# A change to a kernel

A Trainium2 kernel in raw Bass. Each change is traced through the code before it is run; then its result is given, and at the end why.

## The inputs

From the reference program:

~~~python
kernel_name = 'mk_vit_tower_d1_tok_img768_r4_a41bc5'
~~~

The reference program's inputs, by name, type and shape:

~~~text
x: float32 [16, 3, 96, 96]
L0_tok_conv_w: float32 [192, 3, 16, 16]
L0_tok_conv_b: float32 [192]
L0_tok_pos_table: float32 [1024, 192]
L0_attn_w_in: float32 [576, 192]
L0_attn_w_out: float32 [192, 192]
L0_ffn_Wg: float32 [128, 192]
L0_ffn_e_bias: float32 [128]
L0_ffn_W_gate_up: float32 [128, 192, 928]
L0_ffn_W_down: float32 [128, 464, 192]
L0_ffn_Wsg: float32 [192, 928]
L0_ffn_Wsu: float32 [192, 928]
L0_ffn_Wsd: float32 [928, 192]
~~~

## The kernel

This version passes the check below. Parts that the changes do not touch are left out, as marked.

~~~python
from contextlib import ExitStack
import numpy as np
import concourse.bass as bass
from concourse import mybir
F32 = mybir.dt.float32
BF16 = mybir.dt.bfloat16
I32 = mybir.dt.int32
U32 = mybir.dt.uint32
ALU = mybir.AluOpType
ACT = mybir.ActivationFunctionType
AX = mybir.AxisListType
RMAX = bass.bass_isa.ReduceOp.max
IMAGES, CHANNELS, SIDE, PATCH = 16, 3, 96, 16
GRID = SIDE // PATCH
SEQ = GRID * GRID
TOKENS = IMAGES * SEQ
PIXELS = CHANNELS * PATCH * PATCH
PIX_CHUNKS = PIXELS // 128
D = 192
HALF = D // 2
TABLE_SIDE = 32
TT = 96
NT = TOKENS // TT
HEADS, HD = 12, 16
HEADS_HALF = HEADS // 2
PAIRS = IMAGES // 2
SLOT = 64
ROW = HEADS * SEQ
REP = 3
GROUPS = HEADS // REP
E, TOPK, CAP, INNER = 128, 6, 192, 464
WIDE = 2 * INNER
DOWN_FULL = 3
DOWN_REST = INNER - DOWN_FULL * 128
KEPT_MAX = TOKENS * TOPK
XROWS = KEPT_MAX + TT
XCOLS = D + 2
ITEMS_MAX = E + KEPT_MAX // (TT + 1)
TABLE = ITEMS_MAX + 5
RING = 4
NOWHERE = 65536.0
ROUTE_SCALE = 2.5
MAGIC = 12582912.0
QMAX = 127.0
TINY = 1e-8
EPS = 1e-5
C_IDENT = 0
C_BEFORE = 128
C_ONES = 256
C_POS = 384
C_COUNT = C_POS + TOKENS
C_HEADK = C_COUNT + TABLE
C_HEADV = C_HEADK + HEADS_HALF * SEQ
C_INDEX = C_HEADV + D
C_END = C_INDEX + 2
def constants():
    c = np.zeros((128, C_END), np.float32)
    c[:, C_IDENT:C_IDENT + 128] = np.eye(128)
    c[:, C_BEFORE:C_BEFORE + 128] = np.triu(np.ones((128, 128)), 1)
    c[:, C_ONES:C_ONES + 128] = 1
    for t in range(TOKENS):
        c[t % SEQ, C_POS + t] = 1
    c[SEQ, C_POS:C_POS + TOKENS] = 1
    c[:, C_COUNT:C_COUNT + TABLE] = np.arange(TABLE)
    for p in range(HALF):
        h = p // HD
        c[p, C_HEADK + h * SEQ:C_HEADK + (h + 1) * SEQ] = 1
    for p in range(REP * SEQ):
        for h in range(HEADS):
            if h % REP == p // SEQ:
                c[p, C_HEADV + h * HD:C_HEADV + (h + 1) * HD] = 1
    c[:, C_INDEX] = np.arange(128)
    c[:, C_INDEX + 1] = np.arange(128) + TOKENS
    return c
def table_steps():
    edges = np.arange(1.0 / TABLE_SIDE, 1.0, 1.0 / TABLE_SIDE, dtype=np.float32)
    at = np.arange(0.0, 1.0 - 1e-6, 1.0 / GRID, dtype=np.float32)
    return [int(v) for v in np.searchsorted(edges, at, side="right")]
def vit_tower(nc, patches, conv_w, conv_b, pos_table, w_in, w_out, w_gate, e_bias,
              w_gate_up, w_down, ws_gate, ws_up, ws_down, consts, out):
    steps = table_steps()
    x_rows = nc.dram_tensor("x_rows", [XROWS, XCOLS], F32).ap()
    sums = nc.dram_tensor("sums", [TOKENS + TT, D], F32).ap()
    with ExitStack() as ctx:
        def sem(name):
            return ctx.enter_context(nc.semaphore(name))
        def keep(name, shape, dt=F32):
            return ctx.enter_context(nc.sbuf_tensor(name, shape, dt))
        cst = keep("cst", [128, C_END])
        ident = cst[:, C_IDENT:C_IDENT + 128]
        before = cst[:, C_BEFORE:C_BEFORE + 128]
# ... lines 92 to 104 left out
        zrow = keep("zrow", [TT, XCOLS])
# ... lines 106 to 109 left out
        ps = ctx.enter_context(nc.psum_tensor("ps", [128, 8, 512], F32))
        def bank_b(i, n):
            return ps[:, i, 0:n // 2].bitcast(BF16)
        with ExitStack() as part:
            def attn(name, shape, dt=F32):
                return part.enter_context(nc.sbuf_tensor(name, shape, dt))
# ... lines 116 to 146 left out
        def moe(name, shape, dt=F32):
            return ctx.enter_context(nc.sbuf_tensor(name, shape, dt))
# ... lines 149 to 165 left out
        ecol = moe("ecol", [128, 16])
# ... lines 167 to 170 left out
        tab = moe("tab", [1, 6, TABLE], I32)
        limit = moe("limit", [TT, TABLE + 1])
        r_gu = moe("r_gu", [HALF, RING, 2 * WIDE])
        r_d = moe("r_d", [128, RING, (DOWN_FULL + 1) * D])
        xt = moe("xt", [TT, XCOLS])
        xT = moe("xT", [HALF, 2, TT])
        silu_g = moe("silu_g", [TT, INNER])
        inner = moe("inner", [TT, INNER])
        innerT = moe("innerT", [128, DOWN_FULL + 1, TT])
        cur = moe("cur", [TT, 2])
        prev = moe("prev", [TT, 1])
        go = moe("go", [TT, 3])
        goal = moe("goal", [TT, 1], I32)
        yrow = moe("yrow", [TT, D])
        sh_g = moe("sh_g", [TT, INNER])
        sh_u = moe("sh_u", [TT, INNER])
        sh_i = moe("sh_i", [TT, INNER])
        sh_iT = moe("sh_iT", [128, DOWN_FULL + 1, TT])
        sh_y = moe("sh_y", [TT, NT, D])
        (WI_S, WI_I, WO_S, WO_I, Z_S, Z_I, Q_S, K_S, V_S, Q_I, K_I, V_I, S_U, S_S, S_I,
         A_S, A_I, C_U, C_S, C_I, Y_U, Y_S, Y_I, R_S, R_I, T0) = range(26)
        def col(i, p=128):
            return sc[0:p, i:i + 1]
        ld_conv, ld_pix, ld_const, ld_pos = sem("ld_conv"), [sem(f"ld_pix{i}") for i in range(2)], sem("ld_const"), sem("ld_pos")
# ... lines 195 to 222 left out
        sh_T_done, sh_T_ready, sh_y_done, sh_y_ready = sem("sh_T_done"), sem("sh_T_ready"), sem("sh_y_done"), sem("sh_y_ready")
        sums_ready, sums_stored = sem("sums_ready"), sem("sums_stored")
        gu_loaded, d_loaded, rest_loaded, weights_ready = sem("gu_loaded"), sem("d_loaded"), sem("rest_loaded"), sem("weights_ready")
        x_loaded, xT_done, xT_ready = sem("x_loaded"), sem("xT_done"), sem("xT_ready")
        g_done, u_done, silu_ready, inner_ready = sem("g_done"), sem("u_done"), sem("silu_ready"), sem("inner_ready")
        iT_done, iT_ready, yy_done, y_ready, y_added = sem("iT_done"), sem("iT_ready"), sem("yy_done"), sem("y_ready"), sem("y_added")
        noted, goal_step, y_taken = sem("noted"), sem("goal_step"), sem("y_taken")
        dve_chain = sem("dve_chain")
        stored = sem("stored")
        block = ctx.enter_context(nc.Block())
        @block.sync
        def _(sp):
            sp.dma_start(cw[:], conv_w).then_inc(ld_conv, 16)
            for i in range(2):
                half = slice(i * TOKENS // 2, (i + 1) * TOKENS // 2)
                sp.dma_start(xp[:, :, half], patches[:, :, half]).then_inc(ld_pix[i], 16)
            sp.dma_start(wi[:], w_in).then_inc(ld_wi, 16)
            sp.dma_start(wo[:], w_out).then_inc(ld_wo, 16)
            for i in range(2):
                part = slice(i * INNER, (i + 1) * INNER)
                sp.dma_start(sh_gu[:, i, :, 0:INNER], ws_gate[:, part].rearrange("(c p) n -> p c n", p=HALF)).then_inc(ld_shared, 16)
                sp.dma_start(sh_gu[:, i, :, INNER:WIDE], ws_up[:, part].rearrange("(c p) n -> p c n", p=HALF)).then_inc(ld_shared, 16)
                full = ws_down[i * INNER:i * INNER + DOWN_FULL * 128, :]
                sp.dma_start(sh_d[:, i, 0:DOWN_FULL, :], full.rearrange("(c p) n -> p c n", p=128)).then_inc(ld_shared, 16)
                sp.dma_start(sh_d[0:DOWN_REST, i, DOWN_FULL, :], ws_down[i * INNER + DOWN_FULL * 128:(i + 1) * INNER, :]).then_inc(ld_shared, 16)
            sp.wait_ge(tables_ready, 1)
            sp.wait_ge(rows_zeroed, 16)
            n_used = sp.value_load(tab[0:1, 4, 1:2], min_val=1, max_val=E)
            with sp.Fori(0, n_used) as i:
                expert = sp.value_load(tab[0:1, 2, bass.ds(i, 1)], min_val=0, max_val=E - 1)
                free_at = sp.value_load(tab[0:1, 3, bass.ds(i, 1)], min_val=1, max_val=ITEMS_MAX + 2)
                sp.wait_ge(yy_done, free_at)
                sp.nop()
                slot = i % RING
                sp.dma_start(r_gu[:, bass.ds(slot, 1), :].rearrange("p a (c n) -> p (a c) n", c=2),
                             w_gate_up[bass.ds(expert, 1)].rearrange("a (c p) n -> p (a c) n", p=HALF)).then_inc(gu_loaded, 16)
                sp.dma_start(r_d[:, bass.ds(slot, 1), 0:DOWN_FULL * D].rearrange("p a (c n) -> p (a c) n", n=D),
                             w_down[bass.ds(expert, 1), 0:DOWN_FULL * 128, :].rearrange("a (c p) n -> p (a c) n", p=128)).then_inc(d_loaded, 16)
                sp.dma_start(r_d[0:DOWN_REST, bass.ds(slot, 1), DOWN_FULL * D:(DOWN_FULL + 1) * D].rearrange("p a n -> p (a n)"),
                             w_down[bass.ds(expert, 1), DOWN_FULL * 128:INNER, :].rearrange("a p n -> p (a n)")).then_inc(rest_loaded, 16)
                sp.wait_ge(d_loaded, 16 * i + 16)
                sp.wait_ge(rest_loaded, 16 * i + 16)
                sp.wait_ge(gu_loaded, 16 * i + 16)
                sp.sem_inc(weights_ready, 1)
            n_items = sp.value_load(tab[0:1, 4, 0:1], min_val=1, max_val=ITEMS_MAX)
            sp.wait_ge(y_added, 16 * n_items + 32)
            sp.dma_start(out, sums[0:TOKENS, :]).then_inc(stored, 16)
            sp.wait_ge(stored, 16)
        @block.gpsimd
        def _(pool):
            pool.memset(am[:], 0.0).then_inc(zeroed, 1)
            pool.memset(magic[:], MAGIC).then_inc(zeroed, 1)
            pool.memset(q_q[:], 0.0).then_inc(zeroed, 1)
            pool.memset(aT[:], 0.0).then_inc(zeroed, 1)
            pool.memset(zrow[:], 0.0).then_inc(zeroed, 1)
            n = [0]
            def all_max(first, width=1):
                n[0] += 1
                pool.wait_ge(amax, n[0])
                pool.partition_all_reduce(gm[:, first:first + width], am[:, first:first + width], 128, RMAX).then_inc(gmax, 1)
            all_max(0)
            all_max(1)
            all_max(2)
            for kc in range(2):
                pool.wait_ge(zT_ready, 2 * kc + 2)
                pool.tensor_copy(z_rep[:, kc, :, :].rearrange("p b (a k) -> p b a k", a=REP),
                                 zT[:, kc, :].rearrange("p (b k) -> p b k", b=IMAGES).unsqueeze(2).to_broadcast([HALF, IMAGES, REP, SEQ])).then_inc(zrep_ready, 1)
            all_max(3, 3)
            all_max(6)
            all_max(7)
            all_max(8)
            all_max(9)
            all_max(10)
            pool.wait_ge(zeroed, 5)
            pool.dma_start(x_rows.rearrange("(a p) c -> p a c", p=TT),
                           zrow[:, :].unsqueeze(1).to_broadcast([TT, XROWS // TT, XCOLS])).then_inc(rows_zeroed, 16)
            pool.dma_start(sums[TOKENS:TOKENS + TT, :], zrow[:, 0:D]).then_inc(y_added, 16)
            def shared_product(n):
                pool.wait_ge(sh_silu, n + 1)
                pool.wait_ge(sh_u_ready, n + 1)
                if n >= 1:
                    pool.wait_ge(sh_T_done, n)
                pool.tensor_tensor(sh_i[:], sh_g[:], sh_u[:], ALU.mult).then_inc(sh_in_ready, 1)
            pool.wait_ge(z2_ready, 1)
            for k in range(TOPK):
                shared_product(k)
                pool.tensor_copy(pairs[:, :, k, 0:D], z2[:, :, :]).then_inc(zcopy_ready, 1)
            pool.wait_ge(rows_zeroed, 16)
            pool.wait_ge(zcopy_ready, TOPK)
            for i in range(NT):
                pool.wait_ge(pairs_ready, i + 1)
                for k in range(TOPK):
                    pool.indirect_dma_start(x_rows[:, :], bass.IndirectOffsetOnAxis(dest_i[:, i, k:k + 1], 0),
                                            pairs[:, i, k, :], None, bounds_check=XROWS - 1, oob_is_err=False).then_inc(scattered, 16)
                shared_product(TOPK + i)
            pool.wait_ge(tables_ready, 1)
            pool.wait_ge(sums_stored, 16)
            n_items = pool.value_load(tab[0:1, 4, 0:1], min_val=1, max_val=ITEMS_MAX)
            end = pool.snap(n_items + 1)
            last_row = pool.to_reg(TOKENS + TT - 1)
            with pool.Fori(0, end) as i:
                pool.wait_ge(y_added, 16 * i + 16)
                pool.wait_ge(y_ready, i + 2)
                pool.sem_inc(y_taken, 1)
                pool.indirect_dma_start(sums[:, :], bass.IndirectOffsetOnAxis(goal[:, 0:1], 0), yrow[:, :], None,
                                        bounds_check=last_row, compute_op=ALU.add).then_inc(y_added, 16)
        @block.scalar
        def _(act):
            act.dma_start(cst[:], consts).then_inc(ld_const, 16)
            for i in range(GRID):
                for a in range(2):
# ... lines 334 to 345 left out
            for i in range(3):
                act.wait_ge(conv_done, i + 1)
                act.activation(h[:, 2 * i:2 * i + 2, :], ps[0:TT, i, 0:2 * D].rearrange("p (a c) -> p a c", a=2), ACT.Copy).then_inc(h_ready, 1)
            act.wait_ge(var_ready, 1)
            act.activation(nrm[:, 1, :], nrm[:, 0, :], ACT.Sqrt).then_inc(std_ready, 1)
# ... lines 351 to 403 left out
            for g in range(4):
                kc, half = g // 2, g % 2
                act.wait_ge(z2T_done, g + 1)
                act.activation(z2T[:, kc, half * 288:(half + 1) * 288], ps[0:HALF, g, 0:288], ACT.Copy).then_inc(z2T_ready, 1)
            for i in range(2):
                n = 4 if i == 0 else 2
                act.wait_ge(logits_done, i + 1)
                act.activation(sig[:, 4 * i:4 * i + n, :], ps[0:TT, 4 + i, 0:n * E].rearrange("p (a c) -> p a c", a=n), ACT.Sigmoid).then_inc(sig_ready, 1)
            for t in range(NT):
                for half in range(2):
                    n = 2 * t + half
                    act.wait_ge(sh_gu_done, 2 * n + 1)
                    if n >= 1:
                        act.wait_ge(sh_in_ready, n)
                    act.activation(sh_g[:], ps[0:TT, 0, 0:INNER], ACT.Silu).then_inc(sh_silu, 1)
                    act.wait_ge(sh_gu_done, 2 * n + 2)
                    act.activation(sh_u[:], ps[0:TT, 1, 0:INNER], ACT.Copy).then_inc(sh_u_ready, 1)
                    act.wait_ge(sh_T_done, n + 1)
                    if n >= 1:
                        act.wait_ge(sh_y_done, n)
                    act.activation(sh_iT[:, 0:DOWN_FULL, :], ps[:, 2, 0:DOWN_FULL * TT].rearrange("p (a c) -> p a c", c=TT), ACT.Copy).then_inc(sh_T_ready, 1)
                    act.activation(sh_iT[0:DOWN_REST, DOWN_FULL, :], ps[0:DOWN_REST, 2, DOWN_FULL * TT:(DOWN_FULL + 1) * TT], ACT.Copy).then_inc(sh_T_ready, 1)
                act.wait_ge(sh_y_done, 2 * t + 2)
                act.activation(sh_y[:, t, :], ps[0:TT, 3, 0:D], ACT.Copy).then_inc(sh_y_ready, 1)
            act.wait_ge(sums_ready, 1)
            act.dma_start(sums[0:TOKENS, :].rearrange("(t p) d -> p t d", p=TT), sh_y[:, :, :]).then_inc(sums_stored, 16)
            act.wait_ge(tables_ready, 1)
            act.wait_ge(scattered, 16 * NT * TOPK)
            n_items = act.value_load(tab[0:1, 4, 0:1], min_val=1, max_val=ITEMS_MAX)
            first_row = act.value_load(tab[0:1, 1, 0:1], min_val=0, max_val=KEPT_MAX)
            act.dma_start(xt[:, :], x_rows[bass.ds(first_row, TT), :]).then_inc(x_loaded, 16)
            act.wait_ge(xT_done, 1)
            act.activation(xT[:, :, :], ps[0:HALF, 4, 0:2 * TT].rearrange("p (a c) -> p a c", a=2), ACT.Copy).then_inc(xT_ready, 1)
            act.sem_inc(silu_ready, 1)
            act.wait_ge(noted, 1)
            with act.Fori(0, n_items + 1) as i:
                next_row = act.value_load(tab[0:1, 1, bass.ds(i + 1, 1)], min_val=0, max_val=KEPT_MAX)
                act.dma_start(xt[:, :], x_rows[bass.ds(next_row, TT), :]).then_inc(x_loaded, 16)
                act.wait_ge(g_done, i + 1)
                act.wait_ge(inner_ready, i + 1)
                act.activation(silu_g[:], ps[0:TT, 0, 0:INNER], ACT.Silu).then_inc(silu_ready, 1)
                act.wait_ge(xT_done, i + 2)
                act.activation(xT[:, :, :], ps[0:HALF, 4, 0:2 * TT].rearrange("p (a c) -> p a c", a=2), ACT.Copy).then_inc(xT_ready, 1)
                act.wait_ge(noted, i + 2)
                act.nop()
        @block.tensor
        def _(pe):
            pe.wait_ge(ld_conv, 16)
            pe.wait_ge(ld_const, 16)
            pe.wait_ge(ld_pos, 16 * (2 * GRID + 1))
            for t in range(NT):
# ... lines 455 to 460 left out
                if t % 2:
                    mm.then_inc(conv_done, 1)
            def turned(src, first_bank, ready, done):
                pe.wait_ge(ready, 1)
                for g in range(4):
                    kc, half = g // 2, g % 2
                    for j in range(3):
                        mm = pe.transpose(ps[0:HALF, first_bank + g, j * TT:(j + 1) * TT],
                                          src[:, 3 * half + j, kc * HALF:(kc + 1) * HALF], ident[0:TT, 0:TT])
                    mm.then_inc(done, 1)
# ... lines 471 to 606 left out
            pe.matmul(ps[0:TT, 7, 0:TABLE], lim_col[:, 0, :], oh[:, 0, :], start=True, stop=False)
            pe.matmul(ps[0:TT, 7, 0:TABLE], lim_col[:, 1, :], oh[:, 1, :], start=False, stop=True).then_inc(table_done, 1)
            for n in range(8, 12):
                shared(n)
            pe.wait_ge(tables_ready, 1)
            pe.wait_ge(sh_T_ready, 24)
            pe.wait_ge(sh_y_ready, NT)
            n_items = pe.value_load(tab[0:1, 4, 0:1], min_val=1, max_val=ITEMS_MAX)
            pe.wait_ge(x_loaded, 16)
            def turn_x():
                for kc in range(2):
                    mm = pe.transpose(ps[0:HALF, 4, kc * TT:(kc + 1) * TT], xt[:, kc * HALF:(kc + 1) * HALF], ident[0:TT, 0:TT])
                mm.then_inc(xT_done, 1)
            turn_x()
            pe.sem_inc(yy_done, 1)
            with pe.Fori(0, n_items + 1) as i:
                order = pe.value_load(tab[0:1, 0, bass.ds(i, 1)], min_val=0, max_val=E - 1)
                slot = order % RING
                gu = r_gu[:, bass.ds(slot, 1), :].rearrange("p a n -> p (a n)")
                pe.wait_ge(weights_ready, order + 1)
                pe.wait_ge(xT_ready, i + 1)
                pe.wait_ge(silu_ready, i + 1)
                for kc in range(2):
                    mm = pe.matmul(ps[0:TT, 0, 0:INNER], xT[:, kc, :], gu[:, kc * WIDE:kc * WIDE + INNER], start=(kc == 0), stop=(kc == 1))
                mm.then_inc(g_done, 1)
                pe.wait_ge(inner_ready, i + 1)
                for j in range(DOWN_FULL):
                    pe.transpose(ps[:, 2, j * TT:(j + 1) * TT], inner[:, j * 128:(j + 1) * 128], ident[0:TT, 0:TT])
                pe.transpose(ps[0:DOWN_REST, 2, DOWN_FULL * TT:(DOWN_FULL + 1) * TT], inner[:, DOWN_FULL * 128:INNER],
                             ident[0:TT, 0:TT]).then_inc(iT_done, 1)
                for kc in range(2):
                    mm = pe.matmul(ps[0:TT, 1, 0:INNER], xT[:, kc, :], gu[:, kc * WIDE + INNER:(kc + 1) * WIDE], start=(kc == 0), stop=(kc == 1))
                mm.then_inc(u_done, 1)
                pe.wait_ge(x_loaded, 16 * i + 32)
                turn_x()
                pe.wait_ge(iT_ready, 2 * i + 2)
                dn = pe.value_load(tab[0:1, 5, bass.ds(i, 1)], min_val=0, max_val=E - 1)
                pe.wait_ge(weights_ready, dn + 1)
                pe.wait_ge(y_ready, i + 1)
                dslot = dn % RING
                wd = r_d[:, bass.ds(dslot, 1), :].rearrange("p a n -> p (a n)")
                for j in range(DOWN_FULL + 1):
                    rows = 128 if j < DOWN_FULL else DOWN_REST
                    mm = pe.matmul(ps[0:TT, 3, 0:D], innerT[0:rows, j, :], wd[0:rows, j * D:(j + 1) * D],
                                   start=(j == 0), stop=(j == DOWN_FULL))
                mm.then_inc(yy_done, 1)
        @block.vector
        def _(dve):
            chain = [0]
            def link(ins):
                chain[0] += 1
                ins.then_inc(dve_chain, 1)
                dve.wait_ge(dve_chain, chain[0])
            scales = [0]
            def scale(first, unit, size, inverse, n):
                scales[0] += 1
                dve.wait_ge(gmax, n)
                if unit is None:
                    link(dve.tensor_scalar(col(T0), gm[:, first:first + 1], TINY, None, ALU.max))
                else:
                    link(dve.tensor_scalar(col(T0), gm[:, first:first + 1], col(unit), TINY, ALU.mult, ALU.max))
                link(dve.tensor_scalar(col(size), col(T0), 1.0 / QMAX, None, ALU.mult))
                link(dve.reciprocal(col(inverse), col(size)))
                if unit is not None:
                    link(dve.tensor_tensor(col(inverse), col(inverse), col(unit), ALU.mult))
            def root(var, std, t1, t2, n):
                dve.wait_ge(std_ready, n)
                link(dve.reciprocal(t1, std))
                link(dve.tensor_tensor(t2, var, t1, ALU.mult))
                link(dve.tensor_tensor(t1, t2, std, ALU.add))
                link(dve.tensor_scalar(t2, t1, 0.5, None, ALU.mult))
                link(dve.reciprocal(t2, t2))
# ... lines 679 to 696 left out
            def layer_norm(dst, ready, n):
                for t in range(NT):
                    ins = dve.bn_stats(stat[:, t, :], h[:, t, :])
                link(ins)
                for t in range(NT):
                    ins = dve.bn_aggr(mv[:, t, :], stat[:, t, :])
                link(ins)
                dve.tensor_scalar(nrm[:, 0, :], mv[:, :, 1], EPS, None, ALU.add).then_inc(var_ready, 1)
                root(nrm[:, 0, :], nrm[:, 1, :], nrm[:, 2, :], nrm[:, 3, :], n)
                for t in range(NT):
                    ins = dve.tensor_scalar(dst[:, t, :], h[:, t, :], mv[:, t, 0:1], nrm[:, 3, t:t + 1], ALU.subtract, ALU.mult)
                ins.then_inc(ready, 1)
# ... lines 709 to 833 left out
            for t in range(NT):
# ... lines 835 to 855 left out
                if t == 0:
# ... lines 857 to 868 left out
                    dve.tensor_copy(lim_col[:, 0, :], ecol[:, 0:1].to_broadcast([128, TT]))
                    dve.tensor_copy(lim_col[:, 1, :], ecol[:, 15:16].to_broadcast([128, TT])).then_inc(hot_ready, 1)
            dve.wait_ge(table_done, 1)
            dve.memset(tab[:, 4, :], 0)
            dve.memset(tab[:, 5, 0:1], 0)
            link(dve.memset(limit[:, 0:1], 0.0))
            dve.tensor_copy(tab[:, 0, :], ps[0:1, 4, 0:TABLE])
            dve.tensor_copy(tab[:, 5, 1:TABLE], ps[0:1, 4, 0:TABLE - 1])
            dve.tensor_copy(tab[:, 1, :], ps[0:1, 5, 0:TABLE])
            dve.tensor_copy(tab[:, 2, :], ps[0:1, 5, 256:256 + TABLE])
            dve.tensor_scalar(tab[:, 3, :], ps[0:1, 4, 256:256 + TABLE], 1.0, None, ALU.add)
            dve.tensor_copy(tab[:, 4, 0:2], ps[0:1, 6, 0:2])
            dve.tensor_copy(limit[:, 1:TABLE + 1], ps[0:TT, 7, 0:TABLE]).then_inc(tables_ready, 1)
            dve.wait_ge(sh_y_ready, NT)
            dve.tensor_tensor(sh_y[:], sh_y[:], h[:], ALU.add).then_inc(sums_ready, 1)
            dve.memset(prev[:], 0.0)
            dve.memset(inner[:], 0.0).then_inc(inner_ready, 1)
            dve.wait_ge(x_loaded, 16)
            dve.tensor_copy(cur[:], xt[:, D:D + 2]).then_inc(noted, 1)
            dve.wait_ge(tables_ready, 1)
            dve.sem_inc(y_ready, 1)
            n_items = dve.value_load(tab[0:1, 4, 0:1], min_val=1, max_val=ITEMS_MAX)
            slot_index = cst[0:TT, C_INDEX:C_INDEX + 1]
            dummy_row = cst[0:TT, C_INDEX + 1:C_INDEX + 2]
            with dve.Fori(0, n_items + 1) as i:
                dve.wait_ge(iT_done, i + 1)
                dve.tensor_copy(innerT[:, 0:DOWN_FULL, :], ps[:, 2, 0:DOWN_FULL * TT].rearrange("p (a c) -> p a c", c=TT)).then_inc(iT_ready, 1)
                dve.tensor_copy(innerT[0:DOWN_REST, DOWN_FULL, :], ps[0:DOWN_REST, 2, DOWN_FULL * TT:(DOWN_FULL + 1) * TT]).then_inc(iT_ready, 1)
                dve.wait_ge(y_added, 16 * i + 16)
                dve.tensor_tensor(go[:, 0:1], slot_index, limit[:, bass.ds(i, 1)], ALU.is_lt).then_inc(goal_step, 1)
                dve.wait_ge(goal_step, 3 * i + 1)
                dve.wait_ge(noted, i + 1)
                dve.tensor_scalar(go[:, 1:2], prev[:], dummy_row, go[:, 0:1], ALU.subtract, ALU.mult).then_inc(goal_step, 1)
                dve.wait_ge(goal_step, 3 * i + 2)
                dve.tensor_tensor(goal[:], go[:, 1:2], dummy_row, ALU.add).then_inc(goal_step, 1)
                dve.wait_ge(u_done, i + 1)
                dve.wait_ge(silu_ready, i + 2)
                dve.scalar_tensor_tensor(inner[:], ps[0:TT, 1, 0:INNER], cur[:, 0:1], silu_g[:], ALU.mult, ALU.mult).then_inc(inner_ready, 1)
                dve.wait_ge(yy_done, i + 2)
                dve.wait_ge(goal_step, 3 * i + 3)
                dve.tensor_copy(yrow[:], ps[0:TT, 3, 0:D]).then_inc(y_ready, 1)
                dve.wait_ge(x_loaded, 16 * i + 32)
                dve.wait_ge(inner_ready, i + 2)
                dve.tensor_copy(prev[:], cur[:, 1:2]).then_inc(dve_chain, 1)
                dve.wait_ge(dve_chain, i + (chain[0] + 1))
                dve.tensor_copy(cur[:], xt[:, D:D + 2]).then_inc(noted, 1)
_NAMES = ["patches", "conv_w", "conv_b", "pos_table", "w_in", "w_out", "w_gate", "e_bias",
          "w_gate_up", "w_down", "ws_gate", "ws_up", "ws_down", "consts"]
def kernel(x, L0_tok_conv_w, L0_tok_conv_b, L0_tok_pos_table, L0_attn_w_in, L0_attn_w_out, L0_ffn_Wg,
           L0_ffn_e_bias, L0_ffn_W_gate_up, L0_ffn_W_down, L0_ffn_Wsg, L0_ffn_Wsu, L0_ffn_Wsd):
    import concourse.bacc as bacc
    from concourse.bass_utils import run_bass_kernel_spmd
    def halves(w):
        return np.ascontiguousarray(np.asarray(w).T.reshape(2, HALF, -1).transpose(1, 0, 2))
    x = np.asarray(x).reshape(IMAGES, CHANNELS, GRID, PATCH, GRID, PATCH).transpose(1, 3, 5, 0, 2, 4)
    values = [
        np.ascontiguousarray(x.reshape(128, PIX_CHUNKS, TOKENS)),
        np.ascontiguousarray(np.asarray(L0_tok_conv_w).reshape(D, PIXELS).T.reshape(128, PIX_CHUNKS, D)),
        np.asarray(L0_tok_conv_b).reshape(1, D),
        np.asarray(L0_tok_pos_table),
        halves(L0_attn_w_in), halves(L0_attn_w_out), halves(L0_ffn_Wg),
        np.asarray(L0_ffn_e_bias), np.asarray(L0_ffn_W_gate_up), np.asarray(L0_ffn_W_down),
        np.asarray(L0_ffn_Wsg), np.asarray(L0_ffn_Wsu), np.asarray(L0_ffn_Wsd), constants(),
    ]
    nc = bacc.Bacc("TRN2", target_bir_lowering=False, num_devices=1)
    arrays, args = {}, []
    for name, a in zip(_NAMES, values):
        arrays[f"in_{name}"] = np.ascontiguousarray(a)
        args.append(nc.dram_tensor(f"in_{name}", a.shape, mybir.dt.from_np(a.dtype), kind="ExternalInput").ap())
    out = nc.dram_tensor("out_h", (IMAGES, SEQ, D), F32, kind="ExternalOutput").ap()
    vit_tower(nc, *args, out.rearrange("a b c -> (a b) c"))
    result = run_bass_kernel_spmd(nc, [arrays], core_ids=[0])
    return result.results[0]["out_h"]
~~~

## The check

Each version is built for the chip and then run in the instruction-level simulator with its race detector on. The run must end, and the outputs must be finite and agree with the reference within bounds. A version can fail by a data race, a semaphore race, a deadlock, NaN or inf, wrong values, a read of memory that it has not written, or a refusal by the build. The simulator fills memory that was never written with NaN and refuses most reads of bytes that still belong to an earlier tile.

## Change 1, to the kernel above

~~~diff
--- before.py
+++ after.py
@@ -36,7 +36,8 @@
 XROWS = KEPT_MAX + TT
 XCOLS = D + 2
 ITEMS_MAX = E + KEPT_MAX // (TT + 1)
-TABLE = ITEMS_MAX + 5
+PASSES_MAX = ITEMS_MAX // 2 + 1
+TABLE = ITEMS_MAX + 7
 RING = 4
 NOWHERE = 65536.0
 ROUTE_SCALE = 2.5
@@ -52,7 +53,7 @@
 C_HEADK = C_COUNT + TABLE
 C_HEADV = C_HEADK + HEADS_HALF * SEQ
 C_INDEX = C_HEADV + D
-C_END = C_INDEX + 2
+C_END = C_INDEX + 3
 def constants():
     c = np.zeros((128, C_END), np.float32)
     c[:, C_IDENT:C_IDENT + 128] = np.eye(128)
@@ -70,7 +71,7 @@
             if h % REP == p // SEQ:
                 c[p, C_HEADV + h * HD:C_HEADV + (h + 1) * HD] = 1
     c[:, C_INDEX] = np.arange(128)
-    c[:, C_INDEX + 1] = np.arange(128) + TOKENS
+    c[:, C_INDEX + 2] = np.arange(128) + TOKENS
     return c
 def table_steps():
     edges = np.arange(1.0 / TABLE_SIDE, 1.0, 1.0 / TABLE_SIDE, dtype=np.float32)
@@ -80,7 +81,7 @@
               w_gate_up, w_down, ws_gate, ws_up, ws_down, consts, out):
     steps = table_steps()
     x_rows = nc.dram_tensor("x_rows", [XROWS, XCOLS], F32).ap()
-    sums = nc.dram_tensor("sums", [TOKENS + TT, D], F32).ap()
+    sums = [nc.dram_tensor(name, [TOKENS + TT, D], F32).ap() for name in ("sums_even", "sums_odd")]
     with ExitStack() as ctx:
         def sem(name):
             return ctx.enter_context(nc.semaphore(name))
@@ -172,16 +173,16 @@
         limit = moe("limit", [TT, TABLE + 1])
         r_gu = moe("r_gu", [HALF, RING, 2 * WIDE])
         r_d = moe("r_d", [128, RING, (DOWN_FULL + 1) * D])
-        xt = moe("xt", [TT, XCOLS])
+        xt = moe("xt", [TT, 2, XCOLS])
         xT = moe("xT", [HALF, 2, TT])
         silu_g = moe("silu_g", [TT, INNER])
         inner = moe("inner", [TT, INNER])
         innerT = moe("innerT", [128, DOWN_FULL + 1, TT])
-        cur = moe("cur", [TT, 2])
-        prev = moe("prev", [TT, 1])
-        go = moe("go", [TT, 3])
-        goal = moe("goal", [TT, 1], I32)
-        yrow = moe("yrow", [TT, D])
+        cur = moe("cur", [TT, 2, 2])
+        go = moe("go", [TT, 2])
+        goal = moe("goal", [TT, 2], I32)
+        yrow = moe("yrow", [TT, 2, D])
+        last = moe("last", [TT, 2, NT, D])
         sh_g = moe("sh_g", [TT, INNER])
         sh_u = moe("sh_u", [TT, INNER])
         sh_i = moe("sh_i", [TT, INNER])
@@ -223,10 +224,15 @@
         sh_T_done, sh_T_ready, sh_y_done, sh_y_ready = sem("sh_T_done"), sem("sh_T_ready"), sem("sh_y_done"), sem("sh_y_ready")
         sums_ready, sums_stored = sem("sums_ready"), sem("sums_stored")
         gu_loaded, d_loaded, rest_loaded, weights_ready = sem("gu_loaded"), sem("d_loaded"), sem("rest_loaded"), sem("weights_ready")
-        x_loaded, xT_done, xT_ready = sem("x_loaded"), sem("xT_done"), sem("xT_ready")
-        g_done, u_done, silu_ready, inner_ready = sem("g_done"), sem("u_done"), sem("silu_ready"), sem("inner_ready")
-        iT_done, iT_ready, yy_done, y_ready, y_added = sem("iT_done"), sem("iT_ready"), sem("yy_done"), sem("y_ready"), sem("y_added")
-        noted, goal_step, y_taken = sem("noted"), sem("goal_step"), sem("y_taken")
+        def both(name):
+            return [sem(name + "_even"), sem(name + "_odd")]
+        first_x, first_xT = sem("first_x"), sem("first_xT")
+        x_loaded, xT_done, xT_ready = both("x_loaded"), both("xT_done"), both("xT_ready")
+        g_done, u_done, silu_ready, inner_ready = both("g_done"), both("u_done"), both("silu_ready"), both("inner_ready")
+        iT_done, iT_ready, y_ready, y_added = both("iT_done"), both("iT_ready"), both("y_ready"), both("y_added")
+        noted, far_ready, goal_ready, y_taken = both("noted"), both("far_ready"), both("goal_ready"), sem("y_taken")
+        yy_done, bank_zeroed = sem("yy_done"), sem("bank_zeroed")
+        last_loaded, last_added = both("last_loaded"), sem("last_added")
         dve_chain = sem("dve_chain")
         stored = sem("stored")
         block = ctx.enter_context(nc.Block())
@@ -253,7 +259,7 @@
                 free_at = sp.value_load(tab[0:1, 3, bass.ds(i, 1)], min_val=1, max_val=ITEMS_MAX + 2)
                 sp.wait_ge(yy_done, free_at)
                 sp.nop()
-                slot = i % RING
+                slot = (i + 1) % RING
                 sp.dma_start(r_gu[:, bass.ds(slot, 1), :].rearrange("p a (c n) -> p (a c) n", c=2),
                              w_gate_up[bass.ds(expert, 1)].rearrange("a (c p) n -> p (a c) n", p=HALF)).then_inc(gu_loaded, 16)
                 sp.dma_start(r_d[:, bass.ds(slot, 1), 0:DOWN_FULL * D].rearrange("p a (c n) -> p (a c) n", n=D),
@@ -264,9 +270,15 @@
                 sp.wait_ge(rest_loaded, 16 * i + 16)
                 sp.wait_ge(gu_loaded, 16 * i + 16)
                 sp.sem_inc(weights_ready, 1)
-            n_items = sp.value_load(tab[0:1, 4, 0:1], min_val=1, max_val=ITEMS_MAX)
-            sp.wait_ge(y_added, 16 * n_items + 32)
-            sp.dma_start(out, sums[0:TOKENS, :]).then_inc(stored, 16)
+            passes = sp.value_load(tab[0:1, 4, 2:3], min_val=1, max_val=PASSES_MAX)
+            for j in range(2):
+                sp.wait_ge(y_added[j], 16 * passes + 16)
+                sp.sem_inc(weights_ready, 1)
+                sp.dma_start(last[:, j, :, :], sums[j][0:TOKENS, :].rearrange("(t p) d -> p t d", p=TT)).then_inc(last_loaded[j], 16)
+            sp.wait_ge(last_added, 1)
+            sp.wait_ge(x_loaded[1], 16 * passes + 16)
+            sp.sem_inc(weights_ready, 1)
+            sp.dma_start(out.rearrange("(t p) d -> p t d", p=TT), last[:, 0, :, :]).then_inc(stored, 16)
             sp.wait_ge(stored, 16)
         @block.gpsimd
         def _(pool):
@@ -296,7 +308,9 @@
             pool.wait_ge(zeroed, 5)
             pool.dma_start(x_rows.rearrange("(a p) c -> p a c", p=TT),
                            zrow[:, :].unsqueeze(1).to_broadcast([TT, XROWS // TT, XCOLS])).then_inc(rows_zeroed, 16)
-            pool.dma_start(sums[TOKENS:TOKENS + TT, :], zrow[:, 0:D]).then_inc(y_added, 16)
+            pool.dma_start(sums[0][TOKENS:TOKENS + TT, :], zrow[:, 0:D]).then_inc(y_added[0], 16)
+            pool.dma_start(sums[1].rearrange("(a p) d -> p a d", p=TT),
+                           zrow[:, 0:D].unsqueeze(1).to_broadcast([TT, NT + 1, D])).then_inc(y_added[1], 16)
             def shared_product(n):
                 pool.wait_ge(sh_silu, n + 1)
                 pool.wait_ge(sh_u_ready, n + 1)
@@ -317,15 +331,18 @@
                 shared_product(TOPK + i)
             pool.wait_ge(tables_ready, 1)
             pool.wait_ge(sums_stored, 16)
-            n_items = pool.value_load(tab[0:1, 4, 0:1], min_val=1, max_val=ITEMS_MAX)
-            end = pool.snap(n_items + 1)
+            passes = pool.value_load(tab[0:1, 4, 2:3], min_val=1, max_val=PASSES_MAX)
             last_row = pool.to_reg(TOKENS + TT - 1)
-            with pool.Fori(0, end) as i:
-                pool.wait_ge(y_added, 16 * i + 16)
-                pool.wait_ge(y_ready, i + 2)
-                pool.sem_inc(y_taken, 1)
-                pool.indirect_dma_start(sums[:, :], bass.IndirectOffsetOnAxis(goal[:, 0:1], 0), yrow[:, :], None,
-                                        bounds_check=last_row, compute_op=ALU.add).then_inc(y_added, 16)
+            with pool.Fori(0, passes) as i:
+                now = pool.snap(i + 1)
+                soon = pool.snap(i + 2)
+                for j in range(2):
+                    q = 1 - j
+                    pool.wait_ge(y_added[q], 16 * now)
+                    pool.wait_ge(y_ready[q], (now, soon)[j])
+                    pool.sem_inc(y_taken, 1)
+                    pool.indirect_dma_start(sums[q][:, :], bass.IndirectOffsetOnAxis(goal[:, q:q + 1], 0), yrow[:, q, :], None,
+                                            bounds_check=last_row, compute_op=ALU.add).then_inc(y_added[q], 16)
         @block.scalar
         def _(act):
             act.dma_start(cst[:], consts).then_inc(ld_const, 16)
@@ -426,26 +443,28 @@
                 act.wait_ge(sh_y_done, 2 * t + 2)
                 act.activation(sh_y[:, t, :], ps[0:TT, 3, 0:D], ACT.Copy).then_inc(sh_y_ready, 1)
             act.wait_ge(sums_ready, 1)
-            act.dma_start(sums[0:TOKENS, :].rearrange("(t p) d -> p t d", p=TT), sh_y[:, :, :]).then_inc(sums_stored, 16)
+            act.dma_start(sums[0][0:TOKENS, :].rearrange("(t p) d -> p t d", p=TT), sh_y[:, :, :]).then_inc(sums_stored, 16)
             act.wait_ge(tables_ready, 1)
             act.wait_ge(scattered, 16 * NT * TOPK)
-            n_items = act.value_load(tab[0:1, 4, 0:1], min_val=1, max_val=ITEMS_MAX)
-            first_row = act.value_load(tab[0:1, 1, 0:1], min_val=0, max_val=KEPT_MAX)
-            act.dma_start(xt[:, :], x_rows[bass.ds(first_row, TT), :]).then_inc(x_loaded, 16)
-            act.wait_ge(xT_done, 1)
-            act.activation(xT[:, :, :], ps[0:HALF, 4, 0:2 * TT].rearrange("p (a c) -> p a c", a=2), ACT.Copy).then_inc(xT_ready, 1)
-            act.sem_inc(silu_ready, 1)
-            act.wait_ge(noted, 1)
-            with act.Fori(0, n_items + 1) as i:
-                next_row = act.value_load(tab[0:1, 1, bass.ds(i + 1, 1)], min_val=0, max_val=KEPT_MAX)
-                act.dma_start(xt[:, :], x_rows[bass.ds(next_row, TT), :]).then_inc(x_loaded, 16)
-                act.wait_ge(g_done, i + 1)
-                act.wait_ge(inner_ready, i + 1)
-                act.activation(silu_g[:], ps[0:TT, 0, 0:INNER], ACT.Silu).then_inc(silu_ready, 1)
-                act.wait_ge(xT_done, i + 2)
-                act.activation(xT[:, :, :], ps[0:HALF, 4, 0:2 * TT].rearrange("p (a c) -> p a c", a=2), ACT.Copy).then_inc(xT_ready, 1)
-                act.wait_ge(noted, i + 2)
-                act.nop()
+            passes = act.value_load(tab[0:1, 4, 2:3], min_val=1, max_val=PASSES_MAX)
+            for j in range(2):
+                row_j = act.value_load(tab[0:1, 1, j:j + 1], min_val=0, max_val=KEPT_MAX)
+                act.dma_start(xt[:, j, :], x_rows[bass.ds(row_j, TT), :]).then_inc((first_x, x_loaded[1])[j], 16)
+            act.wait_ge(first_xT, 1)
+            act.activation(xT[:, :, :], ps[0:HALF, 4, 0:2 * TT].rearrange("p (a c) -> p a c", a=2), ACT.Copy).then_inc(xT_ready[0], 1)
+            act.sem_inc(silu_ready[1], 1)
+            with act.Fori(0, passes) as i:
+                now = act.snap(i + 1)
+                for j in range(2):
+                    next_row = act.value_load(tab[0:1, 1, bass.ds(2 * i + (j + 2), 1)], min_val=0, max_val=KEPT_MAX)
+                    act.wait_ge(g_done[j], now)
+                    act.wait_ge(inner_ready[1 - j], now)
+                    act.activation(silu_g[:], ps[0:TT, 0, 0:INNER], ACT.Silu).then_inc(silu_ready[j], 1)
+                    act.wait_ge(noted[j], now)
+                    act.nop()
+                    act.dma_start(xt[:, j, :], x_rows[bass.ds(next_row, TT), :]).then_inc(x_loaded[j], 16)
+                    act.wait_ge(xT_done[1 - j], now)
+                    act.activation(xT[:, :, :], ps[0:HALF, 4, 0:2 * TT].rearrange("p (a c) -> p a c", a=2), ACT.Copy).then_inc(xT_ready[1 - j], 1)
         @block.tensor
         def _(pe):
             pe.wait_ge(ld_conv, 16)
@@ -611,45 +630,51 @@
             pe.wait_ge(tables_ready, 1)
             pe.wait_ge(sh_T_ready, 24)
             pe.wait_ge(sh_y_ready, NT)
-            n_items = pe.value_load(tab[0:1, 4, 0:1], min_val=1, max_val=ITEMS_MAX)
-            pe.wait_ge(x_loaded, 16)
-            def turn_x():
+            passes = pe.value_load(tab[0:1, 4, 2:3], min_val=1, max_val=PASSES_MAX)
+            def turn_x(j, done):
                 for kc in range(2):
-                    mm = pe.transpose(ps[0:HALF, 4, kc * TT:(kc + 1) * TT], xt[:, kc * HALF:(kc + 1) * HALF], ident[0:TT, 0:TT])
-                mm.then_inc(xT_done, 1)
-            turn_x()
+                    mm = pe.transpose(ps[0:HALF, 4, kc * TT:(kc + 1) * TT], xt[:, j, kc * HALF:(kc + 1) * HALF], ident[0:TT, 0:TT])
+                mm.then_inc(done, 1)
+            pe.wait_ge(first_x, 16)
+            turn_x(0, first_xT)
             pe.sem_inc(yy_done, 1)
-            with pe.Fori(0, n_items + 1) as i:
-                order = pe.value_load(tab[0:1, 0, bass.ds(i, 1)], min_val=0, max_val=E - 1)
-                slot = order % RING
-                gu = r_gu[:, bass.ds(slot, 1), :].rearrange("p a n -> p (a n)")
-                pe.wait_ge(weights_ready, order + 1)
-                pe.wait_ge(xT_ready, i + 1)
-                pe.wait_ge(silu_ready, i + 1)
-                for kc in range(2):
-                    mm = pe.matmul(ps[0:TT, 0, 0:INNER], xT[:, kc, :], gu[:, kc * WIDE:kc * WIDE + INNER], start=(kc == 0), stop=(kc == 1))
-                mm.then_inc(g_done, 1)
-                pe.wait_ge(inner_ready, i + 1)
-                for j in range(DOWN_FULL):
-                    pe.transpose(ps[:, 2, j * TT:(j + 1) * TT], inner[:, j * 128:(j + 1) * 128], ident[0:TT, 0:TT])
-                pe.transpose(ps[0:DOWN_REST, 2, DOWN_FULL * TT:(DOWN_FULL + 1) * TT], inner[:, DOWN_FULL * 128:INNER],
-                             ident[0:TT, 0:TT]).then_inc(iT_done, 1)
-                for kc in range(2):
-                    mm = pe.matmul(ps[0:TT, 1, 0:INNER], xT[:, kc, :], gu[:, kc * WIDE + INNER:(kc + 1) * WIDE], start=(kc == 0), stop=(kc == 1))
-                mm.then_inc(u_done, 1)
-                pe.wait_ge(x_loaded, 16 * i + 32)
-                turn_x()
-                pe.wait_ge(iT_ready, 2 * i + 2)
-                dn = pe.value_load(tab[0:1, 5, bass.ds(i, 1)], min_val=0, max_val=E - 1)
-                pe.wait_ge(weights_ready, dn + 1)
-                pe.wait_ge(y_ready, i + 1)
-                dslot = dn % RING
-                wd = r_d[:, bass.ds(dslot, 1), :].rearrange("p a n -> p (a n)")
-                for j in range(DOWN_FULL + 1):
-                    rows = 128 if j < DOWN_FULL else DOWN_REST
-                    mm = pe.matmul(ps[0:TT, 3, 0:D], innerT[0:rows, j, :], wd[0:rows, j * D:(j + 1) * D],
-                                   start=(j == 0), stop=(j == DOWN_FULL))
-                mm.then_inc(yy_done, 1)
+            pe.wait_ge(bank_zeroed, 1)
+            with pe.Fori(0, passes) as i:
+                now = pe.snap(i + 1)
+                x_now = pe.snap(16 * now)
+                order = [None, None]
+                for j in range(2):
+                    q = 1 - j
+                    order[j] = pe.value_load(tab[0:1, 0, bass.ds(2 * i + j, 1)], min_val=0, max_val=E)
+                    gu = r_gu[:, bass.ds(order[j] % RING, 1), :].rearrange("p a n -> p (a n)")
+                    pe.wait_ge(weights_ready, order[j])
+                    pe.wait_ge(xT_ready[j], now)
+                    pe.wait_ge(silu_ready[q], now)
+                    for kc in range(2):
+                        mm = pe.matmul(ps[0:TT, 0, 0:INNER], xT[:, kc, :], gu[:, kc * WIDE:kc * WIDE + INNER], start=(kc == 0), stop=(kc == 1))
+                    mm.then_inc(g_done[j], 1)
+                    pe.wait_ge(inner_ready[q], now)
+                    for c in range(DOWN_FULL):
+                        pe.transpose(ps[:, 2, c * TT:(c + 1) * TT], inner[:, c * 128:(c + 1) * 128], ident[0:TT, 0:TT])
+                    pe.transpose(ps[0:DOWN_REST, 2, DOWN_FULL * TT:(DOWN_FULL + 1) * TT], inner[:, DOWN_FULL * 128:INNER],
+                                 ident[0:TT, 0:TT]).then_inc(iT_done[q], 1)
+                    for kc in range(2):
+                        mm = pe.matmul(ps[0:TT, 1, 0:INNER], xT[:, kc, :], gu[:, kc * WIDE + INNER:(kc + 1) * WIDE], start=(kc == 0), stop=(kc == 1))
+                    mm.then_inc(u_done[j], 1)
+                    pe.wait_ge(x_loaded[q], x_now)
+                    turn_x(q, xT_done[q])
+                    if j == 0:
+                        down = pe.value_load(tab[0:1, 5, bass.ds(2 * i, 1)], min_val=0, max_val=E)
+                    else:
+                        down = order[0]
+                    wd = r_d[:, bass.ds(down % RING, 1), :].rearrange("p a n -> p (a n)")
+                    pe.wait_ge(iT_ready[q], now)
+                    pe.wait_ge(y_ready[j], now)
+                    for c in range(DOWN_FULL + 1):
+                        rows = 128 if c < DOWN_FULL else DOWN_REST
+                        mm = pe.matmul(ps[0:TT, 3, 0:D], innerT[0:rows, c, :], wd[0:rows, c * D:(c + 1) * D],
+                                       start=(c == 0), stop=(c == DOWN_FULL))
+                    mm.then_inc(yy_done, 1)
         @block.vector
         def _(dve):
             chain = [0]
@@ -870,48 +895,60 @@
                     dve.tensor_copy(lim_col[:, 1, :], ecol[:, 15:16].to_broadcast([128, TT])).then_inc(hot_ready, 1)
             dve.wait_ge(table_done, 1)
             dve.memset(tab[:, 4, :], 0)
-            dve.memset(tab[:, 5, 0:1], 0)
+            dve.memset(tab[:, 5, 0:1], 1)
+            link(dve.tensor_scalar(ecol[0:1, 5:6], ps[0:1, 6, 0:1], 0.5, -0.25, ALU.mult, ALU.add))
+            link(dve.tensor_scalar(ecol[0:1, 5:6], ecol[0:1, 5:6], MAGIC, MAGIC - 1.0, ALU.add, ALU.subtract))
             link(dve.memset(limit[:, 0:1], 0.0))
-            dve.tensor_copy(tab[:, 0, :], ps[0:1, 4, 0:TABLE])
-            dve.tensor_copy(tab[:, 5, 1:TABLE], ps[0:1, 4, 0:TABLE - 1])
+            dve.tensor_scalar(tab[:, 0, :], ps[0:1, 4, 0:TABLE], 1.0, None, ALU.add)
+            dve.tensor_scalar(tab[:, 5, 1:TABLE], ps[0:1, 4, 0:TABLE - 1], 1.0, None, ALU.add)
             dve.tensor_copy(tab[:, 1, :], ps[0:1, 5, 0:TABLE])
             dve.tensor_copy(tab[:, 2, :], ps[0:1, 5, 256:256 + TABLE])
             dve.tensor_scalar(tab[:, 3, :], ps[0:1, 4, 256:256 + TABLE], 1.0, None, ALU.add)
             dve.tensor_copy(tab[:, 4, 0:2], ps[0:1, 6, 0:2])
+            dve.tensor_copy(tab[:, 4, 2:3], ecol[0:1, 5:6])
             dve.tensor_copy(limit[:, 1:TABLE + 1], ps[0:TT, 7, 0:TABLE]).then_inc(tables_ready, 1)
             dve.wait_ge(sh_y_ready, NT)
             dve.tensor_tensor(sh_y[:], sh_y[:], h[:], ALU.add).then_inc(sums_ready, 1)
-            dve.memset(prev[:], 0.0)
-            dve.memset(inner[:], 0.0).then_inc(inner_ready, 1)
-            dve.wait_ge(x_loaded, 16)
-            dve.tensor_copy(cur[:], xt[:, D:D + 2]).then_inc(noted, 1)
+            dve.wait_ge(sh_T_ready, 24)
+            dve.memset(ps[:, 2, 0:(DOWN_FULL + 1) * TT], 0.0).then_inc(bank_zeroed, 1)
+            link(dve.memset(cur[:, 1, :], 0.0))
+            dve.memset(inner[:], 0.0).then_inc(inner_ready[1], 1)
+            slot_index = cst[0:TT, C_INDEX:C_INDEX + 1]
+            no_and_dummy = cst[0:TT, C_INDEX + 1:C_INDEX + 3]
+            dummy_row = cst[0:TT, C_INDEX + 2:C_INDEX + 3]
+            dve.wait_ge(first_x, 16)
+            dve.tensor_tensor(cur[:, 0, :], xt[:, 0, D:D + 2], no_and_dummy, ALU.subtract).then_inc(noted[0], 1)
             dve.wait_ge(tables_ready, 1)
-            dve.sem_inc(y_ready, 1)
-            n_items = dve.value_load(tab[0:1, 4, 0:1], min_val=1, max_val=ITEMS_MAX)
-            slot_index = cst[0:TT, C_INDEX:C_INDEX + 1]
-            dummy_row = cst[0:TT, C_INDEX + 1:C_INDEX + 2]
-            with dve.Fori(0, n_items + 1) as i:
-                dve.wait_ge(iT_done, i + 1)
-                dve.tensor_copy(innerT[:, 0:DOWN_FULL, :], ps[:, 2, 0:DOWN_FULL * TT].rearrange("p (a c) -> p a c", c=TT)).then_inc(iT_ready, 1)
-                dve.tensor_copy(innerT[0:DOWN_REST, DOWN_FULL, :], ps[0:DOWN_REST, 2, DOWN_FULL * TT:(DOWN_FULL + 1) * TT]).then_inc(iT_ready, 1)
-                dve.wait_ge(y_added, 16 * i + 16)
-                dve.tensor_tensor(go[:, 0:1], slot_index, limit[:, bass.ds(i, 1)], ALU.is_lt).then_inc(goal_step, 1)
-                dve.wait_ge(goal_step, 3 * i + 1)
-                dve.wait_ge(noted, i + 1)
-                dve.tensor_scalar(go[:, 1:2], prev[:], dummy_row, go[:, 0:1], ALU.subtract, ALU.mult).then_inc(goal_step, 1)
-                dve.wait_ge(goal_step, 3 * i + 2)
-                dve.tensor_tensor(goal[:], go[:, 1:2], dummy_row, ALU.add).then_inc(goal_step, 1)
-                dve.wait_ge(u_done, i + 1)
-                dve.wait_ge(silu_ready, i + 2)
-                dve.scalar_tensor_tensor(inner[:], ps[0:TT, 1, 0:INNER], cur[:, 0:1], silu_g[:], ALU.mult, ALU.mult).then_inc(inner_ready, 1)
-                dve.wait_ge(yy_done, i + 2)
-                dve.wait_ge(goal_step, 3 * i + 3)
-                dve.tensor_copy(yrow[:], ps[0:TT, 3, 0:D]).then_inc(y_ready, 1)
-                dve.wait_ge(x_loaded, 16 * i + 32)
-                dve.wait_ge(inner_ready, i + 2)
-                dve.tensor_copy(prev[:], cur[:, 1:2]).then_inc(dve_chain, 1)
-                dve.wait_ge(dve_chain, i + (chain[0] + 1))
-                dve.tensor_copy(cur[:], xt[:, D:D + 2]).then_inc(noted, 1)
+            dve.sem_inc(y_ready[0], 1)
+            for j in range(2):
+                dve.sem_inc(goal_ready[j], 1)
+            passes = dve.value_load(tab[0:1, 4, 2:3], min_val=1, max_val=PASSES_MAX)
+            with dve.Fori(0, passes) as i:
+                now = dve.snap(i + 1)
+                soon = dve.snap(i + 2)
+                x_now = dve.snap(16 * now)
+                for j in range(2):
+                    q = 1 - j
+                    dve.wait_ge(iT_done[q], now)
+                    dve.tensor_copy(innerT[:, :, :], ps[:, 2, 0:(DOWN_FULL + 1) * TT].rearrange("p (a c) -> p a c", c=TT)).then_inc(iT_ready[q], 1)
+                    dve.wait_ge(u_done[j], now)
+                    dve.wait_ge(silu_ready[j], (now, soon)[j])
+                    dve.wait_ge(noted[j], now)
+                    dve.scalar_tensor_tensor(inner[:], ps[0:TT, 1, 0:INNER], cur[:, j, 0:1], silu_g[:], ALU.mult, ALU.mult).then_inc(inner_ready[j], 1)
+                    dve.wait_ge(y_added[q], x_now)
+                    dve.wait_ge(goal_ready[q], now)
+                    dve.scalar_tensor_tensor(go[:, q:q + 1], limit[:, bass.ds(2 * i + j, 1)], slot_index, cur[:, q, 1:2], ALU.is_gt, ALU.mult).then_inc(far_ready[q], 1)
+                    dve.wait_ge(far_ready[q], now)
+                    dve.tensor_tensor(goal[:, q:q + 1], go[:, q:q + 1], dummy_row, ALU.add).then_inc(goal_ready[q], 1)
+                    dve.wait_ge(x_loaded[q], x_now)
+                    dve.wait_ge(inner_ready[q], now)
+                    dve.tensor_tensor(cur[:, q, :], xt[:, q, D:D + 2], no_and_dummy, ALU.subtract).then_inc(noted[q], 1)
+                    dve.wait_ge(yy_done, 2 * i + (j + 2))
+                    dve.wait_ge(goal_ready[q], soon)
+                    dve.tensor_copy(yrow[:, q, :], ps[0:TT, 3, 0:D]).then_inc(y_ready[q], 1)
+            for j in range(2):
+                dve.wait_ge(last_loaded[j], 16)
+            dve.tensor_tensor(last[:, 0, :, :], last[:, 0, :, :], last[:, 1, :, :], ALU.add).then_inc(last_added, 1)
 _NAMES = ["patches", "conv_w", "conv_b", "pos_table", "w_in", "w_out", "w_gate", "e_bias",
           "w_gate_up", "w_down", "ws_gate", "ws_up", "ws_down", "consts"]
 def kernel(x, L0_tok_conv_w, L0_tok_conv_b, L0_tok_pos_table, L0_attn_w_in, L0_attn_w_out, L0_ffn_Wg,
~~~

### Trace

1. Hunks in order.
- Constants: TABLE is ITEMS_MAX+7, PASSES_MAX is new, and C_INDEX gains a zero column, with the dummy row moved to +2.
- DRAM: `sums` becomes two tensors.
- SBUF: `xt`, `cur`, `goal` and `yrow` get two parities; `prev` goes; `last` is new.
- Semaphores: most loop semaphores are doubled; `first_x`, `first_xT`, `bank_zeroed` and others are new.
- SP: slot is (i+1)%4, with a new tail.
- Pool: `sums[1]` is zeroed, and scatters alternate.
- ACT: two steps per pass, with the load moved after `noted`.
- PE: order is one-based, and the down-weight wait is gone.
- DVE: pass count, bank 2 memset, merged `innerT` copy, new goal arithmetic, final add.

2. Sizes. ITEMS_MAX = 128 + 3456//97 = 163, so TABLE = 170 and PASSES_MAX = 82. The largest row index is 2*81+3 = 165, inside 170. Bank use 256+170 = 426 fits 512 columns. SBUF grows by about 11 KiB; the total cannot be formed because allocations are left out.

3. Pass count. The first op gives n/2-0.25, then MAGIC is added and MAGIC-1 subtracted. At MAGIC the fp32 spacing is 1. n=128: 63.75 rounds to 64, giving 65. n=129: 64.25 rounds to 64, giving 65. Steps 2*65 = 130 cover the n+1 needed in both cases. MAGIC-1 = 12582911 is exact. Each op is followed by its `link` wait, and bank 6 is read after `table_done`. Other uses of `ecol` column 5 are left out.

4. Weight slots. SP puts ordinal o in (o+1)%4 and then raises `weights_ready` to o+1. PE reads order = ordinal+1, waits for order, and uses order%4: the same slot. Is the down weight loaded without its wait? Step 0 uses `tab[:, 5, 0:1]` = 1, for which `wait_ge(weights_ready, order[j])` has just passed. Later steps use the previous step's order, already waited for. `yy_done` still starts at 1 and rises once per item step, so `free_at` keeps its meaning.

5. Loading x. Start: `first_x`=16 (xt[0]), `x_loaded[1]`=16. Pass 0, j=0: PE waits `x_loaded[1]`>=16 and turns xt[1]. ACT waits `noted[0]`>=1 and refills xt[0], making `x_loaded[0]`=16, which PE needs at j=1. At j=1 ACT waits `noted[1]`>=1, set at DVE's j=0, and refills xt[1] to 32, which pass 1 needs. Could a refill overtake the PE read? For xt[0] ACT had passed `first_xT`, later `xT_done[0]`; for xt[1] it had passed `xT_done[1]`>=now at j=0. Both reads are finished.

6. xT and bank 4. `xT_ready[0]` starts at 1 and gains one at j=1; `xT_ready[1]` gains one at j=0. PE's waits at now are exact. Each `turn_x` in the loop follows `xT_ready[j]`, so ACT has left bank 4. Its transposes follow the u matmul, and the Trainium skill's TensorE page says matmuls complete in program order, so `xT_done` frees xT.

7. Banks 0 and 1. PE at j=0 waits `silu_ready[1]`>=now (1 at the start, 2 in pass 1); at j=1, `silu_ready[0]`>=now. That clears ACT from bank 0. `inner_ready[q]`>=now clears DVE from bank 1. ACT's write to `silu_g` waits `inner_ready[1-j]`>=now, after its last reader. DVE waits `silu_ready[0]`>=now and `silu_ready[1]`>=soon: both are reached exactly by this step's Silu.

8. Bank 2. `sh_T_ready`=24 means twelve pairs of ACT copies are done. The memset covers 128 partitions and 384 fp32 columns; PE waits `bank_zeroed`. Is the merged copy's partition range 80..127 of block 3 defined? The transpose writes only 80 partitions there, so zeros remain: `first_mm` clears bits, not data, as the Trainium skill's PSUM page has it. Matmul c=3 reads only 80 rows. PE's next bank 2 write comes after its `iT_ready[q]` wait. The `innerT` overwrite comes after DVE's previous `yy_done` wait.

9. Goal, pass 0, j=0, q=1: `cur[1]` was zeroed and linked; limit[0]=0 gives go=0, goal=dummy. `inner` is zero, so the product is zero. In pass 1, cur[1] holds item 1, limit[2] is item 1's, and `yy_done`>=4 is item 1's product (1 + steps 0, 1, 2). `cur` stores row-dummy, exact in fp32, and dummy is added back, so valid rows get their token and others a distinct dummy row.

10. Do the DVE's own reads wait? go to goal: `far_ready[q]`>=now. cur[j] in the Silu product: `noted[j]`>=now. cur[q] in go was covered by that same wait one step earlier. Overwriting cur[q] follows the `far_ready[q]` and `inner_ready[q]` waits. Overwriting go follows `goal_ready[q]`>=now, seeded at 1.

11. yrow and scatter. Before goal[q] or yrow[q] changes, DVE waits `y_added[q]`>=16*now. Pass 0 meets this from the zeroing DMAs, pass 1 from the first scatter. Pool waits `y_ready[1]`>=now and `y_ready[0]`>=soon, with `y_ready[0]` seeded to 1, so both are met by this step's yrow. PE frees bank 3 by `y_ready[j]`>=now: j=0 needs the seed or the former j=1 copy, j=1 the j=0 copy. Each semaphore has one DMA in flight.

12. Cycle check. In step 0 PE sends g, iT, u and the transpose before waiting on `iT_ready[1]`. DVE supplies that after `iT_done[1]`, makes inner and notes xt[1], whose load is preloaded. ACT needs only g, the seed, noted and the transpose. Nothing waits forward. In a middle pass i=30, counts are 31, x 496, and `yy_done` 62 and 63, all reached.

13. Extra trip. For even n, step n+1 handles item n, never scattered before. Its limit comes from one-hot lines left out, as do the two further row lookups. The old loop already took order at n and row at n+1 within declared bounds, and an item past the end should have limit at most 0. This stays a small doubt.

14. Tail. `y_added[j]` ends at 16*passes+16 for both. The base for sums[0] is ordered through `sums_stored`; sums[1] is wholly zeroed, 7*96 = 672 rows. DVE adds after both `last_loaded`; SP stores after `last_added`. SP's extra `weights_ready` increments come after PE's last wait, because the final scatter depends on PE's last product. The last xt load is waited for at 16*passes+16.

15. Operands. GpSimd gets no PSUM operand. The new scalar_tensor_tensor reads SBUF from partition 0 with a [96,1] scalar. The PSUM memset is fp32. All are legal.

16. Weighing. No fault found. The riskiest new access is the refill of `xt[:, j, :]` while PE and DVE use the other parity, closed by `act.wait_ge(noted[j], now)` with the earlier `xT_done` wait. Remaining risk lies in the unseen table lines and SBUF total. The forecast is a pass.

Verdict before the run: it passes the check (chance of passing: 83 in 100).

### Result

The version passed the check.

## Why change 1 passed

A near version failed with a semaphore race:

~~~text
SemaphoreRace: The program ends on core 0 but no engine of the core is ordered after these semaphore increments. Wait for each on core 0 before the program ends (a plain Pool drain also waits for Pool's own DMAs):
  semaphore $194 x_loaded_odd: Activation (I-821) (incremented it to 320)
~~~

From that version to this one:

~~~diff
--- before.py
+++ after.py
@@ -277,4 +277,6 @@
                 sp.dma_start(last[:, j, :, :], sums[j][0:TOKENS, :].rearrange("(t p) d -> p t d", p=TT)).then_inc(last_loaded[j], 16)
             sp.wait_ge(last_added, 1)
+            sp.wait_ge(x_loaded[1], 16 * passes + 16)
+            sp.sem_inc(weights_ready, 1)
             sp.dma_start(out.rearrange("(t p) d -> p t d", p=TT), last[:, 0, :, :]).then_inc(stored, 16)
             sp.wait_ge(stored, 16)
~~~

The place that could most easily break is the last refill of `xt[:, 1, :]`. `x_loaded[1]` gets 16 before the loop and 16 in each pass, so it ends at 16*passes+16. PE and DVE wait on it only at j=0, for `x_now`, which reaches 16*passes. The last refill is issued at j=1 of the last pass, after those waits have been met, and no product uses it. The even parity has no such leftover: `x_loaded[0]` ends at 16*passes, and the last pass waits for that at j=1.

The near version lacks `sp.wait_ge(x_loaded[1], 16 * passes + 16)`. Its message names `x_loaded_odd`, incremented by Activation to 320. Since 320 = 16*19+16, the run had 19 passes and the highest wait was 304. The line added on SP waits for exactly 320 before the final store and `sp.wait_ge(stored, 16)`, so an engine is ordered after the increment.

The deciding rule comes from the message: some engine must be ordered after each such increment before the program ends. Inside the loop, `act.wait_ge(noted[j], now)` and the earlier wait on `xT_done` (`first_xT` for the first refill) keep each refill behind the DVE and PE reads.

On a chip. No chip run of this version is shown, and a pass in the simulator leaves that open.

The trace in hindsight. The forecast was right. Step 14 decided it: "The last xt load is waited for at 16*passes+16" is the line the near version lacked. Step 5 set out the preload that leaves the odd count 16 ahead. Step 16 ranked the refill inside the loop as riskiest, which is a different point from the tail. 

Step 2 could not form the SBUF total, step 3 left other uses of `ecol` column 5 unseen, and step 13 guessed at the limit for an item past the end. The pass shows that the memory fits and that the values agree for these inputs. With 19 passes, n is 36 or 37, and only 36 takes the extra trip, so that doubt is settled only if n was 36. The pass with i=30 in step 12 was not run.

To carry over. When a prefetch loop is split over two parities with a semaphore each, compare each semaphore's final count with the highest value any engine waits for. A last load that nobody uses still needs a wait before the program ends (for Pool's own DMAs a plain Pool drain also serves).
